# Score summation split between the tensor and vector engines, with smaller score buffers and one products semaphore

A Trainium2 kernel in raw Bass, reviewed for correctness before it was run.

## The reference

~~~python
import numpy as np
import jax
import jax.numpy as jnp
def _softmax(x, axis=-1):
    return jax.nn.softmax(x, axis=axis)
def _gelu(x):
    return jax.nn.gelu(x, approximate=True)
def _silu(x):
    return jax.nn.silu(x)
def _sigmoid(x):
    return jax.nn.sigmoid(x)
def _layernorm(x, axis=-1, eps=1e-05):
    m = jnp.mean(x, axis=axis, keepdims=True)
    v = jnp.var(x, axis=axis, keepdims=True)
    return (x - m) / jnp.sqrt(v + eps)
def _scatter_add(tgt, idx, src, axis=0):
    return tgt.at[idx].add(src)
def _segment_sum(src, seg, n):
    return jax.ops.segment_sum(src, seg, n)
kernel_name = 'mk_gnn_resnorm_d1_gnn_r8_9aa351'
def setup_inputs(seed: int=0):
    np.random.seed(seed)
    _w = jnp.asarray
    def _rec_inputs():
        import jax
        import jax.numpy as jnp
        _gk = jax.random.key(seed)
        x = -0.0003929 + 0.9999 * jax.random.normal(jax.random.fold_in(_gk, 1), (4096, 512), jnp.float32)
        src = jax.random.randint(jax.random.fold_in(_gk, 2), (131072,), 0, 4096, jnp.int32)
        dst = jnp.minimum((4096 * jax.random.uniform(jax.random.fold_in(_gk, 3), (131072,)) ** 2.0).astype(jnp.int32), 32767)
        _o = jnp.argsort(dst, stable=True)
        src = src[_o]
        dst = dst[_o]
        edge_attr_8 = -4.48278e-06 + 1.00019 * jax.random.normal(jax.random.fold_in(_gk, 12), (131072, 8), jnp.float32)
        return (x, src, dst, edge_attr_8)
    x, src, dst, edge_attr_8 = _rec_inputs()
    def _L0_gnn_setup():
        import jax, jax.numpy as jnp
        import numpy as np
        L, C, H, E = (4096, 512, 8, 131072)
        D = C // H
        HID = 1024
        EPS = 1e-05
        def _ln(x, g, b):
            mu = jnp.mean(x, axis=-1, keepdims=True)
            var = jnp.var(x, axis=-1, keepdims=True)
            return (x - mu) * jax.lax.rsqrt(var + EPS) * g + b
        def _sparse_attention(z, row, col, bias, Wq, bq, Wk, bk, Wv, bv, Wo, bo):
            q = (z @ Wq + bq).reshape(L, H, D)
            k = (z @ Wk + bk).reshape(L, H, D)
            v = (z @ Wv + bv).reshape(L, H, D)
            scale = 1.0 / jnp.sqrt(jnp.asarray(D, z.dtype))
            scores = jnp.einsum('ehd,ehd->eh', q[row], k[col]) * scale + bias
            m = jax.ops.segment_max(scores, row, num_segments=L)
            p = jnp.exp(scores - m[row])
            ssum = jax.ops.segment_sum(p, row, num_segments=L)
            alpha = p / ssum[row]
            out = jax.ops.segment_sum(alpha[:, :, None] * v[col], row, num_segments=L)
            return out.reshape(L, C) @ Wo + bo
        key = jax.random.key(seed)
        ks = jax.random.split(key, 12)
        s = 0.02
        inp = {'x': jax.random.normal(ks[0], (L, C), jnp.float32), 'row_index': jnp.sort(jax.random.randint(ks[1], (E,), 0, L)), 'col_index': jax.random.randint(ks[2], (E,), 0, L), 'att_bias': jax.random.normal(ks[3], (E, H), jnp.float32), 'Wq': jax.random.normal(ks[4], (C, C), jnp.float32) * s, 'bq': jnp.zeros((C,), jnp.float32), 'Wk': jax.random.normal(ks[5], (C, C), jnp.float32) * s, 'bk': jnp.zeros((C,), jnp.float32), 'Wv': jax.random.normal(ks[6], (C, C), jnp.float32) * s, 'bv': jnp.zeros((C,), jnp.float32), 'Wo': jax.random.normal(ks[7], (C, C), jnp.float32) * s, 'bo': jnp.zeros((C,), jnp.float32), 'ln1_g': jnp.ones((C,), jnp.float32), 'ln1_b': jnp.zeros((C,), jnp.float32), 'ln2_g': jnp.ones((C,), jnp.float32), 'ln2_b': jnp.zeros((C,), jnp.float32), 'W1': jax.random.normal(ks[8], (C, HID), jnp.float32) * s, 'b1': jnp.zeros((HID,), jnp.float32), 'W2': jax.random.normal(ks[9], (HID, C), jnp.float32) * s, 'b2': jnp.zeros((C,), jnp.float32)}
        return inp
    _L0_gnn_all = _L0_gnn_setup()
    _L0_gnn_in = {k: v for k, v in _L0_gnn_all.items() if k in ('Wq', 'bq', 'Wk', 'bk', 'Wv', 'bv', 'Wo', 'bo', 'ln1_g', 'ln1_b', 'ln2_g', 'ln2_b', 'W1', 'b1', 'W2', 'b2')}
    del _L0_gnn_all
    return {'x': x, 'src': src, 'dst': dst, 'edge_attr_8': edge_attr_8, 'L0_gnn_Wq': _L0_gnn_in['Wq'], 'L0_gnn_bq': _L0_gnn_in['bq'], 'L0_gnn_Wk': _L0_gnn_in['Wk'], 'L0_gnn_bk': _L0_gnn_in['bk'], 'L0_gnn_Wv': _L0_gnn_in['Wv'], 'L0_gnn_bv': _L0_gnn_in['bv'], 'L0_gnn_Wo': _L0_gnn_in['Wo'], 'L0_gnn_bo': _L0_gnn_in['bo'], 'L0_gnn_ln1_g': _L0_gnn_in['ln1_g'], 'L0_gnn_ln1_b': _L0_gnn_in['ln1_b'], 'L0_gnn_ln2_g': _L0_gnn_in['ln2_g'], 'L0_gnn_ln2_b': _L0_gnn_in['ln2_b'], 'L0_gnn_W1': _L0_gnn_in['W1'], 'L0_gnn_b1': _L0_gnn_in['b1'], 'L0_gnn_W2': _L0_gnn_in['W2'], 'L0_gnn_b2': _L0_gnn_in['b2']}
def reference(x, src, dst, edge_attr_8, L0_gnn_Wq, L0_gnn_bq, L0_gnn_Wk, L0_gnn_bk, L0_gnn_Wv, L0_gnn_bv, L0_gnn_Wo, L0_gnn_bo, L0_gnn_ln1_g, L0_gnn_ln1_b, L0_gnn_ln2_g, L0_gnn_ln2_b, L0_gnn_W1, L0_gnn_b1, L0_gnn_W2, L0_gnn_b2):
    import jax
    import jax.numpy as jnp
    def _L0_gnn_ref(x, att_bias, Wq, bq, Wk, bk, Wv, bv, Wo, bo, ln1_g, ln1_b, ln2_g, ln2_b, W1, b1, W2, b2, row_index, col_index):
        import jax, jax.numpy as jnp
        import numpy as np
        L, C, H, E = (4096, 512, 8, 131072)
        D = C // H
        HID = 1024
        EPS = 1e-05
        def _ln(x, g, b):
            mu = jnp.mean(x, axis=-1, keepdims=True)
            var = jnp.var(x, axis=-1, keepdims=True)
            return (x - mu) * jax.lax.rsqrt(var + EPS) * g + b
        def _sparse_attention(z, row, col, bias, Wq, bq, Wk, bk, Wv, bv, Wo, bo):
            q = (z @ Wq + bq).reshape(L, H, D)
            k = (z @ Wk + bk).reshape(L, H, D)
            v = (z @ Wv + bv).reshape(L, H, D)
            scale = 1.0 / jnp.sqrt(jnp.asarray(D, z.dtype))
            scores = jnp.einsum('ehd,ehd->eh', q[row], k[col]) * scale + bias
            m = jax.ops.segment_max(scores, row, num_segments=L)
            p = jnp.exp(scores - m[row])
            ssum = jax.ops.segment_sum(p, row, num_segments=L)
            alpha = p / ssum[row]
            out = jax.ops.segment_sum(alpha[:, :, None] * v[col], row, num_segments=L)
            return out.reshape(L, C) @ Wo + bo
        z = _ln(x, ln1_g, ln1_b)
        att = _sparse_attention(z, row_index, col_index, att_bias, Wq, bq, Wk, bk, Wv, bv, Wo, bo)
        x = x + att
        z = _ln(x, ln2_g, ln2_b)
        ff = jax.nn.silu(z @ W1 + b1) @ W2 + b2
        return x + ff
    x = _layernorm(x + _L0_gnn_ref(x, edge_attr_8, L0_gnn_Wq, L0_gnn_bq, L0_gnn_Wk, L0_gnn_bk, L0_gnn_Wv, L0_gnn_bv, L0_gnn_Wo, L0_gnn_bo, L0_gnn_ln1_g, L0_gnn_ln1_b, L0_gnn_ln2_g, L0_gnn_ln2_b, L0_gnn_W1, L0_gnn_b1, L0_gnn_W2, L0_gnn_b2, src, dst), axis=-1)
    return x
_drawn_inputs = setup_inputs
def setup_inputs(seed=0):
    import zlib
    import numpy as np
    out = dict(_drawn_inputs(seed))
    spreads = {'L0_gnn_bq': (0.0, 0.8),
     'L0_gnn_bk': (0.0, 2.0),
     'L0_gnn_bv': (0.0, 0.342),
     'L0_gnn_bo': (0.0, 0.1),
     'L0_gnn_ln1_g': (1.0, 0.6),
     'L0_gnn_ln1_b': (0.0, 0.8),
     'L0_gnn_ln2_g': (1.0, 0.6),
     'L0_gnn_ln2_b': (0.0, 0.8),
     'L0_gnn_b1': (0.0, 0.461),
     'L0_gnn_b2': (0.0, 0.1)}
    factors = {'L0_gnn_Wq': 8.0, 'L0_gnn_Wk': 8.0, 'edge_attr_8': 2.866}
    for name, (base, spread) in spreads.items():
        noise = np.random.default_rng([zlib.crc32(name.encode()), seed]).standard_normal(out[name].shape)
        drawn = base * np.exp(spread * noise) if base else spread * noise
        out[name] = jnp.asarray(drawn.astype(out[name].dtype))
    for name, factor in factors.items():
        out[name] = (out[name] * factor).astype(out[name].dtype)
    return out
~~~

## The kernel before

This version passed the check below.

Parts that the change does not touch are left out, as marked.

~~~python
from contextlib import ExitStack
import concourse.bass as bass
from concourse import mybir
F32 = mybir.dt.float32
BF16 = mybir.dt.bfloat16
I32 = mybir.dt.int32
I16 = mybir.dt.int16
ALU = mybir.AluOpType
ACT = mybir.ActivationFunctionType
AX = mybir.AxisListType
P = 128
HEADS = 8
GROUP = 8
SUB = GROUP // 2
STREAMS = 8
SIDE = STREAMS // 2
REC = 12
LO = 64
EPS = 1e-5
PAIRS = GROUP // 2
PEEL = 5
RING = 3
FRONT = PEEL * GROUP
PAD_BIAS = -3.0e38
FLOOR = -1.0e38
TINY = 1.0e-30
HBUF = 4
RESET_AT = 240
SEED = float(0x5F3759DF - (1 << 31))
WHOLE = 12582912.0
NO_COL = 1 << 20
def layer_kernel(nc, x, src, dst, edge_bias, Wq, bq, Wk, bk, Wv, bv, Wo, bo, ln1_g, ln1_b,
                 ln2_g, ln2_b, W1, b1, W2, b2, out):
    L, C = x.shape
    E = src.shape[0]
    HID = W1.shape[1]
    D = C // HEADS
    NT = L // P
    KT = C // P
    HT = HID // P
    HI = L // LO
    COLS = E // P
    STEPS = COLS // STREAMS
    SPI = STEPS // NT
    TB = COLS // P
    RPP = L // P
    NAREA = (E // GROUP + 6 * L) // PEEL
    NBLK = NAREA * PEEL
    SH = SUB * HEADS
    FOLD = P // SH
    PADN = 80
    SCALE = float(D) ** -0.5
# ... lines 53 to 56 left out
    srcT = nc.dram_tensor("srcT", [COLS, P], I16, kind="Internal").ap()
    hiT = nc.dram_tensor("hiT", [COLS, P], I16, kind="Internal").ap()
    records = nc.dram_tensor("records", [NBLK * GROUP, REC], F32, kind="Internal").ap()
    row_info = nc.dram_tensor("row_info", [L, 4], F32, kind="Internal").ap()
    row_key = nc.dram_tensor("row_key", [L], F32, kind="Internal").ap()
    bias_rows = nc.dram_tensor("bias_rows", [3, 3 * C], BF16, kind="Internal").ap()
    q_rows = nc.dram_tensor("q_rows", [L, C], F32, kind="Internal").ap()
    x_rows = nc.dram_tensor("x_rows", [L, 2 * C], F32, kind="Internal").ap()
    kv = nc.dram_tensor("kv", [L, 2 * C], F32, kind="Internal").ap()
    blocks = records.rearrange("(n g) r -> n (g r)", g=GROUP)
    areas = records.rearrange("(n g) r -> n (g r)", g=FRONT)
    with ExitStack() as ctx:
        def sb(name, shape, dt=F32):
            return ctx.enter_context(nc.sbuf_tensor(name, shape, dt))
        def sem(name):
            return ctx.enter_context(nc.semaphore(name))
        HALF = GROUP * 2 * C
        region_a = sb("region_a", [P, RING * HALF])
        KV = [region_a[:, r * HALF:(r + 1) * HALF].rearrange("p (s c) -> p s c", s=GROUP) for r in range(RING)]
# ... lines 76 to 97 left out
        REGION_C = 17536
# ... lines 99 to 131 left out
        info_sb = part(RPP * 4).rearrange("p (j w) -> p j w", w=4)
        rec_w = [part(STREAMS * REC).rearrange("p (s r) -> p s r", s=STREAMS) for _ in range(2)]
        rank_w, base_w = part(STREAMS), part(STREAMS)
        used_sort = pos_c[0]
        pos_c[0] = 0
        row_q = part(2 * C)
        rec_all = part(4 * FRONT * REC).rearrange("p (s r) -> p s r", r=REC)
        x_w = part(2 * C)
        turned_in, turned_out = part(C), part(C)
        att, z2n = turned_in, turned_in
        attT, z2T = turned_out, part(C)
        s_all, z2 = part(2 * C), part(C)
        hT = part(HID)
        prods = part(GROUP * C).rearrange("p (s c) -> p s c", s=GROUP)
        vw = part(GROUP * C).rearrange("p (s c) -> p s c", s=GROUP)
        scT_sb, vT_sb = part(2 * P), part(C)
        assert max(used_sort, pos_c[0]) <= REGION_C
        pos_i = [sb(f"pos_i{i}", [P, STREAMS], I32) for i in range(2)]
        part_i = sb("part_i", [P, 1], I32)
        part_f = sb("part_f", [P, 1])
        side_i = sb("side_i", [P, 1], I32)
        side_f = sb("side_f", [P, 1])
        ones_bf = sb("ones_bf", [3, P], BF16)
        ident = sb("ident", [P, P])
        fold = sb("fold", [P, SH])
        quarter_f = sb("quarter_f", [P, 1])
        quarter_i = sb("quarter_i", [P, 1], I32)
        eps_t = sb("eps_t", [P, 1])
        offs = sb("offs", [HI, 1])
        ng_f = sb("ng_f", [NT, 1])
        ng_i = sb("ng_i", [NT, 1], I32)
# ... lines 163 to 181 left out
        cols = [sb(f"cols{r}", [P, GROUP], I32) for r in range(RING)]
        out_idx = sb("out_idx", [P, 1], I32)
        sc = sb("sc", [P, GROUP + 1, HEADS])
        pr = sb("pr", [P, GROUP + 2, HEADS])
        m_run = sb("m_run", [P, HEADS])
        l_run = sb("l_run", [P, HEADS])
        l_inv = sb("l_inv", [P, HEADS])
        singles = [ctx.enter_context(nc.psum_tensor(f"bank{i}", [P, 512], F32)) for i in range(4)]
        wide_ps = [ctx.enter_context(nc.psum_tensor(f"wide{b}", [P, 2, 512], F32)) for b in range(2)]
        bank = [singles[0], wide_ps[1][:, 0, :], singles[1], singles[2], singles[3], wide_ps[0][:, 0, :], wide_ps[0][:, 1, :], wide_ps[1][:, 1, :]]
        hist_ps = bank[3][0:HI, :]
        count_ps = bank[0][:, 0:SIDE * LO]
        turn_ps = bank[2]
        rows_ps = bank[0][:, SIDE * LO:SIDE * LO + NT * 4]
        qkv_ps = [bank[3], bank[4], bank[3]]
        scT_ps, sc_ps = bank[0][:, 0:2 * P], bank[0][:, 2 * P:2 * P + 2 * SH]
        vT_ps, acc_ps = bank[1], bank[7]
        wo_ps, q_ps = turn_ps, bank[3]
        h_ps = bank[5:7]
        y_ps, pv_ps = h_ps[0], bank[4][:, 0:(GROUP - 4) * HEADS].rearrange("p (s h) -> p s h", h=HEADS)
        names = """kv00 kv01 kv02 kv03 kv10 kv11 kv12 kv13 kv20 kv21 kv22 kv23 more_loaded rec_loaded src_loaded edges_loaded weights_loaded consts_a pad_ready
            table_cleared bias_cut bias_out bias_in hist_in hist_turned keys_ready turned turned_sb turned_out onehots_free onehots_ready hist_done prefix_in
            prefix_out info_ready info_out keys_loaded srcb0 srcb1 srcb_used hit_ready g_done sel_free oh1_ready
            counted1 table_ready pos_ready rec_ready scat0 scat1 x_loaded stats1 std1 z1_ready z1_turned z1_sb x_out
            qkv_done qkv_sb qkv_out place_ready placed rows_ready ng_turned ng_ready ng_out phase1_dve phase1_act
            phase1_pe weights2 q_loaded xb_ready xb_loaded cols_ready cols_free row_ready prods_a prods_b scT_ready
            scT_sb_ready sc_summed sc_ready p_ready v_pair0 v_pair1 v_pair2 v_pair3 summed0 summed1 summed2 summed3 landed0 landed1 landed2 landed3 vT_sb_ready acc_ready acc_taken
            att_ready att_turned
            att_sb wo_done z2_ready z2_turned z2_sb h_done0 h_done1 h_act0 h_act1 h_ready0 h_ready1 y_done y_taken out_ready out_sent consts_c
            s_ready quiet restarted pool_held dve_held sp_held""".split()
        S = {n: sem(n) for n in names}
        SRCB = [S["srcb0"], S["srcb1"]]
        SCAT = [S["scat0"], S["scat1"]]
        DMA_COUNTS = [S[f"kv{r}{pair}"] for r in range(RING) for pair in range(PAIRS)] + [S["more_loaded"]]
        H_ACT, H_READY = [S["h_act0"], S["h_act1"]], [S["h_ready0"], S["h_ready1"]]
        H_DONE = [S["h_done0"], S["h_done1"]]
        LANDED = [S[f"landed{pair}"] for pair in range(PAIRS)]
        V_READY = [S[f"v_pair{pair}"] for pair in range(PAIRS)]
        SUMMED = [S[f"summed{pair}"] for pair in range(PAIRS)]
        PRODS = [S["prods_a"], S["prods_b"]]
        KVS = [[S[f"kv{h}{pair}"] for pair in range(PAIRS)] for h in range(RING)]
        block = ctx.enter_context(nc.Block())
        def load_count(eng, t):
            return eng.value_load(counts[0:1, bass.ds(t, 1)], min_val=3, max_val=NBLK)
        def count_after(eng, t):
            return load_count(eng, eng.snap(nc.s_assert_within(t + 1, 1, NT, skip_runtime_bounds_check_because="t is a tile")))
        def tiles(eng):
            if eng.engine == mybir.EngineType.PE:
                return nc.Fori(0, NT, engines=[eng.engine], hint_back_edge=True)
            return nc.Fori(0, NT, engines=[eng.engine], head_slot={eng.engine: 0})
        def further(eng, n, body):
            with eng.If(n > 3):
                with nc.Fori(3, n, engines=[eng.engine], head_slot={eng.engine: 0} if eng.engine == mybir.EngineType.PE else None) as i:
                    body(i)
            eng.nop()
        @block.sync
        def _(sp):
# ... lines 239 to 286 left out
            with tiles(sp) as it:
                sp.wait_ge(S["xb_ready"], it + 1)
                sp.dma_start(x_rows[bass.ts(it, P), :], xb_row).then_inc(S["x_out"], 16)
                for j in range(2, SPI):
# ... lines 291 to 302 left out
            with nc.allow_non_contiguous_dma(reason="one word a tile"):
                sp.wait_ge(S["ng_ready"], 1)
                sp.dma_start(counts[0:1, 0:NT], ng_i[:, :]).then_inc(S["ng_out"], 16)
            sp.wait_ge(S["phase1_pe"], 1)
            sp.wait_ge(S["phase1_dve"], 1)
            sp.dma_start(Wo_sb, Wo.rearrange("(k p) n -> p k n", p=P)).then_inc(S["weights2"], 16)
            sp.dma_start(W1_sb, W1.rearrange("(k p) n -> p k n", p=P)).then_inc(S["weights2"], 16)
            sp.dma_start(W2_sb, W2.rearrange("(k p) n -> p k n", p=P)).then_inc(S["weights2"], 16)
            sp.wait_ge(S["ng_out"], 16)
            ring, since, need, n_resets, count, coming = (
# ... lines 313 to 316 left out
            def arrived(r):
# ... lines 318 to 327 left out
                for pair in range(PAIRS):
                    sp.wait_ge(KVS[r][pair], sp.snap(need))
                    sp.sem_inc(LANDED[pair], 1)
                sp.sem_inc(S["cols_free"], 1)
# ... lines 332 to 346 left out
        def _(pool):
# ... lines 348 to 352 left out
            pool.iota(rid_i[:, :], pattern=[[1, LO]], base=0, channel_multiplier=LO).then_inc(S["consts_a"], 1)
            pool.memset(pad_rec[:, :, 0:HEADS], PAD_BIAS).then_inc(S["pad_ready"], 1)
            pool.memset(pad_rec[:, :, HEADS:HEADS + 1].bitcast(I32), NO_COL).then_inc(S["pad_ready"], 1)
            pool.memset(pad_rec[:, :, HEADS + 1:REC], 0.0).then_inc(S["pad_ready"], 1)
            pool.memset(rec_w[0][:, :, HEADS + 1:REC], 0.0).then_inc(S["consts_c"], 1)
            pool.memset(rec_w[1][:, :, HEADS + 1:REC], 0.0).then_inc(S["consts_c"], 1)
            pool.memset(region_a[:, used_early:], 0.0).then_inc(S["consts_c"], 1)
            pool.wait_ge(S["consts_c"], 3)
# ... lines 361 to 374 left out
            pool.wait_ge(S["ng_out"], 16)
            pool.wait_ge(S["phase1_pe"], 1)
            pool.wait_ge(S["rows_ready"], 1)
            names = "groups now ring side off page_left late pages since n_resets n_late n_row n_sent n_x count ahead left".split()
# ... lines 379 to 383 left out
            def take_rows(to, of):
                pool.tensor_copy(to, of).then_inc(S["row_ready"], 1)
                pool.reg_add(n_row, n_row, 1)
                hold(S["row_ready"], pool.snap(n_row))
            def load_tile(u):
                pool.indirect_dma_start(rec_all[:, u * FRONT:(u + 1) * FRONT, :].rearrange("p s r -> p (s r)"), None, areas,
                                        bass.IndirectOffsetOnAxis(ap=row_w[:, 1:2].bitcast(I32), axis=0)).then_inc(S["rec_loaded"], 16)
                pool.indirect_dma_start(row_q[:, u * C:(u + 1) * C], None, q_rows,
                                        bass.IndirectOffsetOnAxis(ap=row_w[:, 0:1].bitcast(I32), axis=0)).then_inc(S["q_loaded"], 16)
            def load_x(u):
                take_rows(row_x[:, :], tile_row(u)[:, 0:1])
                pool.indirect_dma_start(x_w, None, x_rows, bass.IndirectOffsetOnAxis(ap=row_x[:, 0:1], axis=0)).then_inc(S["xb_loaded"], 16)
            def send(u):
                pool.indirect_dma_start(out, bass.IndirectOffsetOnAxis(ap=out_idx[:, 0:1], axis=0), s_all[:, u * C:(u + 1) * C], None).then_inc(S["out_sent"], 16)
            def tile_row(u):
                return row_all[:, u, :].rearrange("p a w -> p (a w)").bitcast(I32)
            def late_page(t):
                take_rows(row_l[:, :].bitcast(I32), tile_row(bass.ds(t, 1)))
                with pool.If(pool.snap(pages) > 0):
                    pool.tensor_scalar(page[:, :], page[:, :], 1.0, None, ALU.add).then_inc(S["row_ready"], 1)
                with pool.Else():
                    pool.memset(page[:, :], 1.0).then_inc(S["row_ready"], 1)
                pool.reg_add(pages, pages, 1)
                pool.reg_add(n_row, n_row, 1)
                hold(S["row_ready"], pool.snap(n_row))
                pool.tensor_scalar(past[:, :], row_l[:, 2:3], page[:, 0:1], float(NAREA - 1), ALU.is_le, ALU.mult).then_inc(S["row_ready"], 1)
                pool.reg_add(n_row, n_row, 1)
                hold(S["row_ready"], pool.snap(n_row))
                pool.tensor_scalar(area_i[:, :], row_l[:, 1:2].bitcast(I32), page[:, 0:1], past[:, 0:1], ALU.add, ALU.max).then_inc(S["row_ready"], 1)
                pool.reg_add(n_row, n_row, 1)
                hold(S["row_ready"], pool.snap(n_row))
# ... lines 415 to 437 left out
            def take_cols(r, of):
                pool.tensor_copy(cols[r][:, :], rec_all[:, bass.ds(pool.snap(of, min_val=0, max_val=4 * FRONT - GROUP), GROUP), HEADS].bitcast(I32)
                                 ).then_inc(S["cols_ready"], 1)
            def gathers(r):
                if r == 0:
# ... lines 443 to 530 left out
        def _(act):
# ... lines 532 to 590 left out
            def take_scT():
                act.wait_ge(S["scT_ready"], now)
                act.wait_ge(S["sc_summed"], groups)
                act.copy(scT_sb, scT_ps).then_inc(S["scT_sb_ready"], 1)
            def take_vT():
                act.wait_ge(SUMMED[3], now)
                act.wait_ge(S["acc_ready"], groups)
                act.copy(vT_sb, vT_ps[:, :]).then_inc(S["vT_sb_ready"], 1)
            def exponents():
                act.wait_ge(S["sc_ready"], now)
                act.activation(pv_ps, sc[:, 3:GROUP - 1, :], ACT.Exp)
                act.activation(pr[:, 0:GROUP + 1, :], sc[:, :, :], ACT.Exp).then_inc(S["p_ready"], 1)
                act.drain()
            def weigh(pair, reg, freed, t=None, first=False):
                v_part = region_a[:, bass.ds(act.snap(reg, min_val=0, max_val=(RING - 1) * HALF), HALF)].rearrange("p (s c) -> p s c", s=GROUP)
                act.wait_ge(SUMMED[pair], freed)
                for s in (2 * pair, 2 * pair + 1):
                    if s == 1:
# ... lines 609 to 613 left out
                    for hd in range(HEADS):
                        of = slice(hd * D, (hd + 1) * D)
                        last = act.activation(vw[:, s, of], v_part[:, s, C + hd * D:C + (hd + 1) * D], ACT.Copy, scale=pr[:, s + 1, hd:hd + 1])
                last.then_inc(V_READY[pair], 1)
            def turn_att(k):
                act.wait_ge(S["att_turned"], k)
# ... lines 620 to 683 left out
        def _(dve):
# ... lines 685 to 787 left out
            with tiles(dve) as it:
                def step(j):
# ... lines 790 to 811 left out
                    dve.wait_ge(SCAT[b], (it * (SPI // 2) + j // 2) * 16 * STREAMS)
                    dve.tensor_tensor(pos_i[b][:, :], base_w[:, :], rank_w[:, :], ALU.add).then_inc(S["pos_ready"], 1)
                dve.wait_ge(S["x_loaded"], it * 16 + 16)
                dve.bn_stats(stats[:, :], x_in)
# ... lines 816 to 818 left out
                dve.tensor_tensor(xb_row[:, 0:C], x_in, bo_all, ALU.add)
                dve.tensor_tensor(xb_row[:, C:2 * C], x_in, b2_all, ALU.add).then_inc(S["xb_ready"], 1)
                step(0)
                dve.wait_ge(S["std1"], it + 1)
# ... lines 823 to 849 left out
            dve.memset(counts, 3)
            dve.tensor_reduce(ng_f[:, :], turn_ps[0:NT, 0:P], AX.X, ALU.max)
            dve.drain()
            dve.tensor_scalar(ng_i[:, :], ng_f[:, :], 3.0, None, ALU.max).then_inc(S["ng_ready"], 1)
            dve.drain().then_inc(S["phase1_dve"], 1)
            dve.wait_ge(S["ng_out"], 16)
            dve.wait_ge(S["qkv_out"], 32 * NT)
            groups, now, at, was, off, front, page_left, late, count, coming, q_at, older, oldest, sent, bias_at = (dve.alloc_register(f"dve_{n}") for n in (
                "groups", "now", "at", "was", "off", "front", "page_left", "late", "count", "coming", "q_at", "older", "oldest", "sent", "bias_at"))
            for r in (groups, at, was, off, front, late, q_at, older, oldest, sent):
                dve.reg_mov(r, 0)
            dve.reg_mov(now, 1)
            for sem_of in ("v_pair1", "v_pair2"):
                dve.sem_inc(S[sem_of], RING)
            dve.sem_inc(S["s_ready"], 1)
            dve.sem_inc(S["acc_taken"], 2)
            def slots(reg):
                return region_a[:, bass.ds(dve.snap(reg, min_val=0, max_val=(RING - 1) * HALF), HALF)].rearrange("p (s c) -> p s c", s=GROUP)
            def heads(ap):
                return ap.rearrange("p (h d) -> p h d", h=HEADS)
            def products():
                kv_in = slots(at)
                dve.wait_ge(S["scT_ready"], groups)
                for pair in range(PAIRS):
                    of = slice(2 * pair, 2 * pair + 2)
                    dve.wait_ge(LANDED[pair], now)
                    last = dve.tensor_tensor(prods[:, of, :], kv_in[:, of, 0:C],
                                             q_ps[:, :].unsqueeze(1).broadcast_to([P, 2, C]), ALU.mult)
                    if pair % 2:
                        last.then_inc(PRODS[pair // 2], 1)
            def weigh():
                kv_in = slots(was)
                dve.wait_ge(S["p_ready"], groups)
                for s in range(2, GROUP - 2, 2):
                    dve.wait_ge(SUMMED[s // 2], groups)
                    dve.tensor_tensor(vw[:, s:s + 2, :].rearrange("p s (h d) -> p s h d", h=HEADS),
                                      kv_in[:, s:s + 2, C:2 * C].rearrange("p s (h d) -> p s h d", h=HEADS),
                                      pv_ps[:, s - 2:s, :].unsqueeze(3).broadcast_to([P, 2, HEADS, D]),
                                      ALU.mult).then_inc(V_READY[s // 2], 1)
            def scale():
                dve.wait_ge(S["acc_ready"], groups)
                dve.tensor_tensor(heads(acc_ps[:, :]), heads(acc_ps[:, :]), pr[:, 0, :].unsqueeze(2).broadcast_to([P, HEADS, D]),
                                  ALU.mult).then_inc(S["acc_taken"], 1)
            def add_weights():
                dve.tensor_tensor(pr[:, GROUP + 1, :], l_run[:, :], pr[:, 0, :], ALU.mult)
                dve.drain()
                dve.tensor_reduce(l_run[:, :], pr[:, 1:GROUP + 2, :].rearrange("p s h -> p h s"), AX.X, ALU.add)
            def first_weights():
                dve.tensor_reduce(l_run[:, :], pr[:, 1:GROUP + 1, :].rearrange("p s h -> p h s"), AX.X, ALU.add)
            def finish(k):
                dve.tensor_scalar(l_inv[:, :], l_run[:, :], TINY, None, ALU.max)
                dve.drain()
                dve.reciprocal(l_inv[:, :], l_inv[:, :])
                dve.drain()
                dve.wait_ge(S["z2_turned"], k)
                dve.wait_ge(S["acc_ready"], groups)
                dve.tensor_tensor(heads(att), heads(acc_ps[:, :]), l_inv[:, :].unsqueeze(2).broadcast_to([P, HEADS, D]), ALU.mult).then_inc(S["att_ready"], 1)
                dve.drain().then_inc(S["acc_taken"], 1)
            def softmax(bias):
                dve.wait_ge(S["sc_summed"], groups)
                dve.tensor_tensor(sc[:, 1:GROUP + 1, :], sc_ps.rearrange("p (s h) -> p s h", s=GROUP), bias, ALU.add)
                dve.drain()
                dve.tensor_reduce(m_run[:, :], sc[:, :, :].rearrange("p s h -> p h s"), AX.X, ALU.max)
                dve.drain()
                dve.tensor_tensor(sc[:, :, :], sc[:, :, :], m_run[:, :].unsqueeze(1).broadcast_to([P, GROUP + 1, HEADS]),
                                  ALU.subtract).then_inc(S["sc_ready"], 1)
                dve.drain()
            def silu(k, a):
                of = slice(a * HID // 2, (a + 1) * HID // 2)
                dve.wait_ge(H_ACT[a], k)
                dve.scalar_tensor_tensor(hT[:, of], h_ps[a][:, :], 1.0, hT[:, of], ALU.add, ALU.mult).then_inc(H_READY[a], 1)
            def summed(reg):
                return s_all[:, bass.ds(dve.snap(reg, min_val=0, max_val=C), C)]
            def take_y(k, s_w):
                dve.wait_ge(S["y_done"], k + 1)
                dve.tensor_tensor(s_w, s_w, y_ps[:, :], ALU.add).then_inc(S["y_taken"], 1)
                dve.drain()
            def last_norm(u, s_w):
# ... lines 928 to 935 left out
            def inverse_root(of):
                dve.tensor_scalar(var_w[:, :], mv[:, 2 * of + 1:2 * of + 2], EPS, None, ALU.add)
                dve.drain()
                dve.tensor_scalar(root[:, :].bitcast(I32), var_w[:, :].bitcast(I32), -0.5, SEED, ALU.mult, ALU.add)
                for three in (3.0, 12.0, 768.0):
                    dve.drain()
                    dve.scalar_tensor_tensor(root_t[:, :], root[:, :], var_w[:, 0:1], root[:, :], ALU.mult, ALU.mult)
                    dve.drain()
                    dve.scalar_tensor_tensor(root[:, :], root_t[:, :], -three, root[:, :], ALU.add, ALU.mult)
                dve.drain()
                dve.tensor_scalar(rstd[:, of:of + 1], root[:, :], 2.0 ** -13, None, ALU.mult)
                dve.drain()
            def middle(k):
                dve.wait_ge(S["xb_loaded"], k * 16)
                dve.wait_ge(S["wo_done"], k)
                dve.tensor_tensor(z2, wo_ps[:, :], x_w[:, 0:C], ALU.add)
                dve.drain()
                dve.bn_stats(stats[:, :], z2)
# ... lines 954 to 958 left out
            def residual(s_w):
                dve.tensor_tensor(s_w, z2, x_w[:, C:2 * C], ALU.add).then_inc(S["s_ready"], 1)
                dve.drain()
            def body(t, stage):
                if stage == 0:
                    hold(S["q_loaded"], t * 16 + 16)
                    dve.tensor_copy(q_ps[:, :], row_q[:, bass.ds(dve.snap(q_at, min_val=0, max_val=C), C)])
                    dve.drain()
                products()
                if stage == 0:
                    with dve.If(t > 0):
                        weigh()
                        scale()
                        add_weights()
                        dve.drain()
                    with dve.If(t > 2):
                        dve.reg_add(oldest, oldest, 1)
                        silu(dve.snap(oldest), 1)
                    dve.memset(sc[:, 0, :], FLOOR)
                else:
                    weigh()
                    dve.tensor_copy(sc[:, 0, :], m_run[:, :])
                if stage == 1:
                    with dve.If(t > 2):
                        take_y(dve.snap(oldest), summed(dve.snap(dve.snap(q_at) * -1 + C)))
                    with dve.If(t > 0):
                        finish(t)
                    first_weights()
                    dve.drain()
                if stage == 2:
                    scale()
                    add_weights()
                    with dve.If(t > 1):
                        silu(dve.snap(older), 0)
                    dve.drain()
# ... lines 994 to 997 left out
                dve.reg_add(groups, groups, 1)
                dve.reg_add(now, now, 1)
                dve.reg_mov(was, at)
                dve.reg_mov(at, dve.snap(dve.snap(dve.snap(at) + HALF) % (RING * HALF)))
                if stage == 2:
                    dve.reg_mov(coming, count_after(dve, t))
                if stage < 3:
                    page_in = rec_all[:, bass.ds(dve.snap(front, min_val=0, max_val=FRONT), FRONT), 0:HEADS]
                    softmax(page_in[:, stage * GROUP:(stage + 1) * GROUP, :])
                else:
# ... lines 1008 to 1010 left out
                    with dve.If(dve.snap(page_left) < 1):
                        dve.reg_mov(off, dve.snap(dve.snap(late) + 2 * FRONT))
                        dve.reg_mov(late, dve.snap(dve.snap(late) * -1 + FRONT))
                        dve.reg_mov(page_left, PEEL)
                    softmax(rec_all[:, bass.ds(dve.snap(bias_at, min_val=0, max_val=4 * FRONT - GROUP), GROUP), 0:HEADS])
                if stage == 0:
                    with dve.If(t > 1):
# ... lines 1018 to 1068 left out
        def _(pe):
# ... lines 1070 to 1096 left out
            pe.wait_ge(S["prefix_in"], 1)
            pe.matmul(turn_ps[0:HI, 0:1], triT[0:HI, 0:HI], offs[:, :], start=True, stop=True).then_inc(S["prefix_out"], 1)
            pe.wait_ge(S["info_ready"], 1)
            pe.matmul(bank[0][:, 0:SIDE * LO + NT * 4], zeros_bf[:, 0:P], zeros_bf[:, 0:SIDE * LO + NT * 4], start=True, stop=True)
# ... lines 1101 to 1107 left out
            with tiles(pe) as it:
                def place():
                    pe.wait_ge(S["place_ready"], it + 1)
                    pe.matmul(rows_ps, place_oh, tile_info[:, :, :].rearrange("p t w -> p (t w)"), start=False, stop=True,
                              skip_group_check=True).then_inc(S["placed"], 1)
                def step(j):
                    st = it * SPI + j
# ... lines 1115 to 1128 left out
                def project(w):
                    pe.wait_ge(S["qkv_sb"], it * 3 + w // 2)
                    pe.matmul(qkv_ps[w][:, :], ones_bf[:, :], bias_bf[:, w * C:(w + 1) * C], start=True, stop=False)
                    for c in range(KT):
                        last = pe.matmul(qkv_ps[w][:, :], zT1[:, c * P:(c + 1) * P], Wqkv[:, w, c, :],
# ... lines 1134 to 1137 left out
                for c in range(KT):
                    last = pe.transpose(turn_ps[:, c * P:(c + 1) * P], z1[:, c * P:(c + 1) * P], ident[:, :])
                last.then_inc(S["z1_turned"], 1)
                for j in range(1, SPI):
# ... lines 1142 to 1148 left out
            pe.wait_ge(S["z1_sb"], NT)
            pe.transpose(turn_ps[0:NT, 0:P], widest, ident[:, :]).then_inc(S["ng_turned"], 1)
            pe.wait_ge(S["qkv_done"], 3 * NT)
            pe.sem_inc(S["phase1_pe"], 1)
            pe.wait_ge(S["qkv_sb"], 3 * NT)
            pe.wait_ge(S["sel_free"], STEPS + 1)
            pe.wait_ge(S["ng_out"], 16)
            groups, now, ahead, count, coming, older, oldest = (pe.alloc_register(f"pe_{n}") for n in ("groups", "now", "ahead", "count", "coming", "older", "oldest"))
            pe.reg_mov(older, 0)
            pe.reg_mov(oldest, 0)
            pe.reg_mov(groups, 0)
            pe.reg_mov(now, 1)
            pe.reg_mov(ahead, RING)
            for sem_of in ("y_taken", "y_done", "z2_turned", "acc_ready", "summed0", "summed1", "summed2", "summed3"):
                pe.sem_inc(S[sem_of], 1)
            prod_cols = prods.rearrange("p s (h j i) -> p i (s h) j", h=HEADS, j=FOLD)
            def sum_d(a):
                if a == 0:
                    pe.wait_ge(S["scT_sb_ready"], groups)
                    pe.wait_ge(S["sc_ready"], groups)
                pe.wait_ge(PRODS[a], now)
                for i in range(D // FOLD):
                    last = pe.matmul(scT_ps[:, a * P:(a + 1) * P], prod_cols[:, i, a * SH:(a + 1) * SH], ident[:, :],
                                     start=i == 0, stop=i == D // FOLD - 1, is_transpose=True)
                if a == 1:
                    last.then_inc(S["scT_ready"], 1)
            def turn_scores():
                pe.wait_ge(S["scT_sb_ready"], now)
                for a in range(2):
                    last = pe.matmul(sc_ps[:, a * SH:(a + 1) * SH], scT_sb[:, a * P:(a + 1) * P], fold[:, :], start=True, stop=True)
                last.then_inc(S["sc_summed"], 1)
            def sum_v(pair):
                if pair == 0:
                    pe.wait_ge(S["vT_sb_ready"], groups)
                pe.wait_ge(V_READY[pair], ahead)
                for s in (2 * pair, 2 * pair + 1):
                    for c in range(KT):
                        last = pe.matmul(vT_ps[:, c * P:(c + 1) * P], vw[:, s, c * P:(c + 1) * P], ident[:, :],
                                         start=s == 0 and c == 0, stop=s == GROUP - 1, is_transpose=True,
                                         skip_group_check=True)
                last.then_inc(SUMMED[pair], 1)
            def turn_sum(first=False):
                pe.wait_ge(S["vT_sb_ready"], groups)
                pe.wait_ge(S["acc_taken"], groups)
                for c in range(KT):
                    last = pe.matmul(acc_ps[:, c * P:(c + 1) * P], vT_sb[:, c * P:(c + 1) * P], ident[:, :],
                                     start=first and c == 0, stop=c == KT - 1, is_transpose=True, skip_group_check=True)
                last.then_inc(S["acc_ready"], 1)
            def turn_att(k):
                pe.wait_ge(S["att_ready"], k)
                for c in range(KT):
                    last = pe.transpose(turn_ps[:, c * P:(c + 1) * P], att[:, c * P:(c + 1) * P], ident[:, :])
                last.then_inc(S["att_turned"], 1)
            def out_proj(k):
                pe.wait_ge(S["weights2"], 48)
                pe.wait_ge(S["att_sb"], k)
                for c in range(KT):
                    last = pe.matmul(wo_ps[:, :], attT[:, c * P:(c + 1) * P], Wo_sb[:, c, :], start=c == 0, stop=c == KT - 1)
                last.then_inc(S["wo_done"], 1)
            def turn_z2(k):
                pe.wait_ge(S["z2_ready"], k)
                for c in range(KT):
                    last = pe.transpose(turn_ps[:, c * P:(c + 1) * P], z2n[:, c * P:(c + 1) * P], ident[:, :])
                last.then_inc(S["z2_turned"], 1)
            def up(k, a):
# ... lines 1214 to 1218 left out
                        last = pe.matmul(h_ps[m // 4][:, (m % 4) * P:(m % 4 + 1) * P], W1_sb[:, c, m * P:(m + 1) * P],
                                         z2T[:, c * P:(c + 1) * P], start=c == 0, stop=c == KT - 1)
                last.then_inc(H_DONE[a], 1)
            def down(k, a):
                pe.wait_ge(H_READY[a], k)
                for m in range(a * HT // 2, (a + 1) * HT // 2):
                    last = pe.matmul(y_ps[:, :], hT[:, m * P:(m + 1) * P], W2_sb[:, m, :], start=m == 0, stop=m == HT - 1)
                if a == 1:
                    last.then_inc(S["y_done"], 1)
            def body(t, stage):
                if stage == 1:
                    with pe.If(t > 1):
                        pe.reg_add(older, older, 1)
                        turn_z2(pe.snap(older))
                    pe.nop()
                sum_d(0)
                if stage == 0:
                    with pe.If(t > 0):
                        turn_sum()
                    sum_d(1)
                    turn_scores()
                    with pe.If(t > 0):
                        sum_v(0)
                        sum_v(1)
                        sum_v(2)
                        sum_v(3)
                        with pe.If(t > 2):
                            pe.reg_add(oldest, oldest, 1)
                            down(pe.snap(oldest), 0)
                    with pe.If(t > 2):
                        down(pe.snap(oldest), 1)
                    pe.nop()
                else:
                    if stage == 1:
                        with pe.If(t > 0):
                            turn_sum()
                    else:
                        turn_sum(stage == 2)
                    sum_d(1)
                    turn_scores()
                    sum_v(0)
                    sum_v(1)
                    if stage == 2:
                        pe.reg_mov(coming, count_after(pe, t))
                    sum_v(2)
                    sum_v(3)
                if stage == 1:
                    with pe.If(t > 1):
                        up(pe.snap(older), 0)
                if stage == 2:
                    with pe.If(t > 1):
                        up(pe.snap(older), 1)
                if stage == 1:
                    with pe.If(t > 0):
                        turn_att(t)
                if stage == 2:
                    with pe.If(t > 0):
                        out_proj(t)
                for r in (groups, now, ahead):
                    pe.reg_add(r, r, 1)
            pe.reg_mov(coming, load_count(pe, 0))
# ... lines 1280 to 1284 left out
            turn_sum()
            for pair in range(PAIRS):
                sum_v(pair)
            for r in (groups, now):
                pe.reg_add(r, r, 1)
            turn_sum()
# ... lines 1291 to 1304 left out
_INS = ["x", "src", "dst", "edge_attr_8"] + ["L0_gnn_" + n for n in (
    "Wq", "bq", "Wk", "bk", "Wv", "bv", "Wo", "bo", "ln1_g", "ln1_b", "ln2_g", "ln2_b", "W1", "b1", "W2", "b2")]
def kernel(**inputs):
# ... lines 1308 to 1313 left out
    for name in _INS:
        a = _np.ascontiguousarray(inputs[name])
        arrays[f"in_{name}_dram"] = a
        args.append(nc.dram_tensor(f"in_{name}_dram", a.shape, _mybir.dt.from_np(a.dtype), kind="ExternalInput").ap())
    shape = inputs["x"].shape
    args.append(nc.dram_tensor("out_0_dram", shape, _mybir.dt.float32, kind="ExternalOutput").ap())
# ... lines 1320 to 1323 left out
~~~

## The change

The dot products of the eight edge slots in a group were all summed by accumulated PE transposes, an ACT copy and a fold matmul. The change keeps that path for the first four slots and lets the vector engine sum the other four with one `tensor_reduce` straight into the second half of `sc_ps`. This halves the transposes and the ACT copy, shrinks `scT_ps` and `scT_sb`, and needs only one semaphore from the products to PE. The reduction sits before the wait on `sc_summed` so that it overlaps the PE path.

~~~diff
--- before.py
+++ after.py
@@ -143,9 +143,9 @@
         s_all, z2 = part(2 * C), part(C)
         hT = part(HID)
         prods = part(GROUP * C).rearrange("p (s c) -> p s c", s=GROUP)
         vw = part(GROUP * C).rearrange("p (s c) -> p s c", s=GROUP)
-        scT_sb, vT_sb = part(2 * P), part(C)
+        scT_sb, vT_sb = part(P), part(C)
         assert max(used_sort, pos_c[0]) <= REGION_C
         pos_i = [sb(f"pos_i{i}", [P, STREAMS], I32) for i in range(2)]
         part_i = sb("part_i", [P, 1], I32)
         part_f = sb("part_f", [P, 1])
@@ -193,9 +193,9 @@
         count_ps = bank[0][:, 0:SIDE * LO]
         turn_ps = bank[2]
         rows_ps = bank[0][:, SIDE * LO:SIDE * LO + NT * 4]
         qkv_ps = [bank[3], bank[4], bank[3]]
-        scT_ps, sc_ps = bank[0][:, 0:2 * P], bank[0][:, 2 * P:2 * P + 2 * SH]
+        scT_ps, sc_ps = bank[0][:, 0:P], bank[0][:, P:P + 2 * SH]
         vT_ps, acc_ps = bank[1], bank[7]
         wo_ps, q_ps = turn_ps, bank[3]
         h_ps = bank[5:7]
         y_ps, pv_ps = h_ps[0], bank[4][:, 0:(GROUP - 4) * HEADS].rearrange("p (s h) -> p s h", h=HEADS)
@@ -203,9 +203,9 @@
             table_cleared bias_cut bias_out bias_in hist_in hist_turned keys_ready turned turned_sb turned_out onehots_free onehots_ready hist_done prefix_in
             prefix_out info_ready info_out keys_loaded srcb0 srcb1 srcb_used hit_ready g_done sel_free oh1_ready
             counted1 table_ready pos_ready rec_ready scat0 scat1 x_loaded stats1 std1 z1_ready z1_turned z1_sb x_out
             qkv_done qkv_sb qkv_out place_ready placed rows_ready ng_turned ng_ready ng_out phase1_dve phase1_act
-            phase1_pe weights2 q_loaded xb_ready xb_loaded cols_ready cols_free row_ready prods_a prods_b scT_ready
+            phase1_pe weights2 q_loaded xb_ready xb_loaded cols_ready cols_free row_ready prods_ready scT_ready
             scT_sb_ready sc_summed sc_ready p_ready v_pair0 v_pair1 v_pair2 v_pair3 summed0 summed1 summed2 summed3 landed0 landed1 landed2 landed3 vT_sb_ready acc_ready acc_taken
             att_ready att_turned
             att_sb wo_done z2_ready z2_turned z2_sb h_done0 h_done1 h_act0 h_act1 h_ready0 h_ready1 y_done y_taken out_ready out_sent consts_c
             s_ready quiet restarted pool_held dve_held sp_held""".split()
@@ -217,9 +217,8 @@
         H_DONE = [S["h_done0"], S["h_done1"]]
         LANDED = [S[f"landed{pair}"] for pair in range(PAIRS)]
         V_READY = [S[f"v_pair{pair}"] for pair in range(PAIRS)]
         SUMMED = [S[f"summed{pair}"] for pair in range(PAIRS)]
-        PRODS = [S["prods_a"], S["prods_b"]]
         KVS = [[S[f"kv{h}{pair}"] for pair in range(PAIRS)] for h in range(RING)]
         block = ctx.enter_context(nc.Block())
         def load_count(eng, t):
             return eng.value_load(counts[0:1, bass.ds(t, 1)], min_val=3, max_val=NBLK)
@@ -874,10 +873,10 @@
                     of = slice(2 * pair, 2 * pair + 2)
                     dve.wait_ge(LANDED[pair], now)
                     last = dve.tensor_tensor(prods[:, of, :], kv_in[:, of, 0:C],
                                              q_ps[:, :].unsqueeze(1).broadcast_to([P, 2, C]), ALU.mult)
-                    if pair % 2:
-                        last.then_inc(PRODS[pair // 2], 1)
+                    if pair == 1:
+                        last.then_inc(S["prods_ready"], 1)
             def weigh():
                 kv_in = slots(was)
                 dve.wait_ge(S["p_ready"], groups)
                 for s in range(2, GROUP - 2, 2):
@@ -905,8 +904,10 @@
                 dve.wait_ge(S["acc_ready"], groups)
                 dve.tensor_tensor(heads(att), heads(acc_ps[:, :]), l_inv[:, :].unsqueeze(2).broadcast_to([P, HEADS, D]), ALU.mult).then_inc(S["att_ready"], 1)
                 dve.drain().then_inc(S["acc_taken"], 1)
             def softmax(bias):
+                dve.tensor_reduce(sc_ps[:, SH:], prods[:, SUB:, :].rearrange("p s (h d) -> p (s h) d", h=HEADS), AX.X, ALU.add)
+                dve.drain()
                 dve.wait_ge(S["sc_summed"], groups)
                 dve.tensor_tensor(sc[:, 1:GROUP + 1, :], sc_ps.rearrange("p (s h) -> p s h", s=GROUP), bias, ALU.add)
                 dve.drain()
                 dve.tensor_reduce(m_run[:, :], sc[:, :, :].rearrange("p s h -> p h s"), AX.X, ALU.max)
@@ -974,8 +975,9 @@
                     with dve.If(t > 2):
                         dve.reg_add(oldest, oldest, 1)
                         silu(dve.snap(oldest), 1)
                     dve.memset(sc[:, 0, :], FLOOR)
+                    dve.drain()
                 else:
                     weigh()
                     dve.tensor_copy(sc[:, 0, :], m_run[:, :])
                 if stage == 1:
@@ -1160,24 +1162,19 @@
             pe.reg_mov(now, 1)
             pe.reg_mov(ahead, RING)
             for sem_of in ("y_taken", "y_done", "z2_turned", "acc_ready", "summed0", "summed1", "summed2", "summed3"):
                 pe.sem_inc(S[sem_of], 1)
-            prod_cols = prods.rearrange("p s (h j i) -> p i (s h) j", h=HEADS, j=FOLD)
-            def sum_d(a):
-                if a == 0:
-                    pe.wait_ge(S["scT_sb_ready"], groups)
-                    pe.wait_ge(S["sc_ready"], groups)
-                pe.wait_ge(PRODS[a], now)
+            prod_cols = prods[:, 0:SUB, :].rearrange("p s (h j i) -> p i (s h) j", h=HEADS, j=FOLD)
+            def sum_d():
+                pe.wait_ge(S["scT_sb_ready"], groups)
+                pe.wait_ge(S["sc_ready"], groups)
+                pe.wait_ge(S["prods_ready"], now)
                 for i in range(D // FOLD):
-                    last = pe.matmul(scT_ps[:, a * P:(a + 1) * P], prod_cols[:, i, a * SH:(a + 1) * SH], ident[:, :],
-                                     start=i == 0, stop=i == D // FOLD - 1, is_transpose=True)
-                if a == 1:
-                    last.then_inc(S["scT_ready"], 1)
+                    last = pe.matmul(scT_ps, prod_cols[:, i, :], ident[:, :], start=i == 0, stop=i == D // FOLD - 1, is_transpose=True)
+                last.then_inc(S["scT_ready"], 1)
             def turn_scores():
                 pe.wait_ge(S["scT_sb_ready"], now)
-                for a in range(2):
-                    last = pe.matmul(sc_ps[:, a * SH:(a + 1) * SH], scT_sb[:, a * P:(a + 1) * P], fold[:, :], start=True, stop=True)
-                last.then_inc(S["sc_summed"], 1)
+                pe.matmul(sc_ps[:, 0:SH], scT_sb, fold[:, :], start=True, stop=True).then_inc(S["sc_summed"], 1)
             def sum_v(pair):
                 if pair == 0:
                     pe.wait_ge(S["vT_sb_ready"], groups)
                 pe.wait_ge(V_READY[pair], ahead)
@@ -1230,13 +1227,12 @@
                     with pe.If(t > 1):
                         pe.reg_add(older, older, 1)
                         turn_z2(pe.snap(older))
                     pe.nop()
-                sum_d(0)
+                sum_d()
                 if stage == 0:
                     with pe.If(t > 0):
                         turn_sum()
-                    sum_d(1)
                     turn_scores()
                     with pe.If(t > 0):
                         sum_v(0)
                         sum_v(1)
@@ -1253,9 +1249,8 @@
                         with pe.If(t > 0):
                             turn_sum()
                     else:
                         turn_sum(stage == 2)
-                    sum_d(1)
                     turn_scores()
                     sum_v(0)
                     sum_v(1)
                     if stage == 2:
~~~

## The check

The check is the build for the chip, then a run in the instruction-level simulator with its race detector on. The run must end, and the outputs must be finite and agree with the reference within bounds. The ways it can end:

A. it passes
B. a data race: two accesses to the same memory (SBUF, PSUM or DRAM) that nothing orders, a PSUM bank conflict among them
C. a semaphore race: a wait that different increments can meet, or an increment or clear that is not ordered with a wait and can change what the wait sees
D. deadlock or hang: instructions wait on each other for ever, whether the build finds the cycle, the simulator stops, or the run times out
E. NaN or inf turns up in an output or on the way
F. wrong values: finite, but they differ from the reference by more than the check allows
G. a read of memory that was never written or still holds another tile's data, or an access out of bounds
H. the build refuses the kernel: no space, an operand or instruction that the hardware rules do not allow, or a check of the builder such as low-precision accumulation
I. the chip stops the program with an error

## The review, before the run

**Bank 0, the place of least trust.** `scT_ps, sc_ps = bank[0][:, 0:P], bank[0][:, P:P + 2 * SH]` keeps both in one 2 KiB bank: columns 0–127 and 128–191. Bank 0 now has four kinds of access per group besides the DVE read of `sc_ps` in the bias add:
- PE `sum_d` writes columns 0–127.
- ACT `act.copy(scT_sb, scT_ps)` reads columns 0–127.
- PE `turn_scores` writes columns 128–159.
- DVE `tensor_reduce(sc_ps[:, SH:], ...)` writes columns 160–191.

Before the change these accesses formed a chain: `scT_ready`, `scT_sb_ready`, `sc_summed`, then the DVE read, then the next products. DVE touched the bank only after `dve.wait_ge(S["sc_summed"], groups)`. The new reduction stands in front of that wait.

Other waits that might order it, for body g:
- `prods_ready` is raised at pair 1, so it starts PE. It does not hold DVE.
- `weigh` waits for `SUMMED` at g. With one seeded count and one `sum_v` per body from body 1, bodies up to g-1 supply that count.
- `p_ready` at g covers exponents of groups up to g-1.
- `scale` and `finish` wait for `acc_ready` at g. The seed is 1 and `turn_sum` first runs in body 2, so this needs `turn_sum` of body g. PE issues that after `sum_d` but before `turn_scores`. It therefore orders `sum_d` against the reduction, but neither the ACT copy nor `turn_scores`.
- In bodies 0 and 1 (t = 0, stages 0 and 1) there is no `scale` or `finish`, so even `sum_d` is unordered.

So in every group the DVE write and the PE write of `turn_scores` are unordered in one bank over all 128 partitions. No visible wait orders the ACT read against it either. The columns are disjoint, but the Trainium skill's PSUM page says a collision is by bank and 32-partition quadrant, not by address.

The overlap is realistic. The reduction covers 32 × 64 = 2048 elements per partition, about 2 µs at one element per cycle. It starts two products after `sum_d` was released in body 0.

**Same-engine order on `prods[:, SUB:]`.** DVE writes it in pairs 2 and 3 and reads it in the reduction. The added drain covers stage 0. Stages 1 and 2 already end in a drain. Stage 3 is left out, and its four lines fit the same pattern. The drain after the reduction covers the read of `sc_ps`.

**Reuse of `prods` by PE.** `dve.wait_ge(S["scT_ready"], groups)` still holds the next products until `sum_d` has read slots 0–3. Safe.

**Counts.** `prods_ready` rises once per group and PE waits for `now`, which starts at 1. `scT_ready` and `sc_summed` keep one increment per group. Safe.

**Deadlock.** `sum_d` now finishes before `turn_sum`, so `scT_ready` comes earlier. DVE gains no wait. No new cycle.

**Shapes.** SH is 32, FOLD is 4, and `prod_cols[:, i, :]` is 32 × 4 = 128 columns over 16 trips. `fold` is [128, 32]. The reduction's `(s h)` order matches the `p (s h)` view in `softmax`, and the strides 512 and 64 merge. Safe.

**Accumulate bits.** `turn_scores` with `start=True` clears bits in the whole bank but leaves data, so the DVE half survives. `sum_d` starts its own group each time. Safe in values.

**Numerics and space.** Everything is fp32, only the order of the sum differs, and the buffers shrink. DVE writes PSUM in a 4-byte dtype. Safe.

What could make it pass is a detector that compares only bytes, since the columns are disjoint. Every other phase-2 buffer has its own bank or a serial handover, which suggests the bank rule is enforced.

Chances: A 0.19, B 0.71, C 0.01, D 0.02, E 0.01, F 0.03, G 0.01, H 0.01, I 0.01.

Forecast: B

## The result

The version failed with a data race.

~~~text
PsumBankConflict: PSUM bank conflict (core 0): DVE WRITE(bank0) and the earlier PE WRITE(bank0) both use PSUM bank 0, partitions 0-31, and nothing orders them: the earlier instruction is PE instruction #3753 and engine DVE is only synchronized with PE instructions through #3736. Two engines may not access one 2048-byte PSUM bank within the same 32-partition quadrant at the same time, reads included and whether or not their bytes overlap (here partitions 0-127 on PE and 0-127 on DVE): the bank is one single-ported RAM per partition and the hardware does not arbitrate. On trn2 the NEFF runs to completion and NRT reports TRAINIUM_NC_ERROR_TYPE_PSUM_COLLISION (NRT_EXEC_COMPLETED_WITH_ERR, code 1004), a colliding read can return corrupted data and a colliding Activation or DVE write is mostly dropped; measured for every pairing of a PE write, an Activation read or write and a DVE read or write in one block, clean across quadrants and across banks. Order the two with a semaphore wait, or put them on different banks. (neuron-cc's scheduler fences such pairs, in a pass concourse does not run; Tile serializes the accesses to each PSUM bank.)
Prior Instruction I-3805 :  PE Matmult wait:S[scT_sb_ready]>=R[PE_pe_now] out=[dt.float32@bank0_set+128:[[512, 128], [1, 32]]] in=[dt.float32@fold_set:[[32, 128], [1, 32]], dt.float32@region_c_set+16256:[[17536, 128], [1, 128]]] start_tensor_calc=True stop_tensor_calc=True tile_size=(128, 128) tile_position=(0, 0)  update:S[sc_summed]++1
Current Instruction I-2814 : DVE TensorReduce out=[dt.float32@bank0_set+160:[[512, 128], [1, 32]]] in=[dt.float32@region_c_set+10112:[[17536, 128], [64, 32], [1, 64]]] op=AluOpType.add axis=AxisListType.X 
~~~

## The repair

A later version passed the same check. Against the failing version:

~~~diff
--- before.py
+++ after.py
@@ -188,19 +188,19 @@
         l_inv = sb("l_inv", [P, HEADS])
         singles = [ctx.enter_context(nc.psum_tensor(f"bank{i}", [P, 512], F32)) for i in range(4)]
         wide_ps = [ctx.enter_context(nc.psum_tensor(f"wide{b}", [P, 2, 512], F32)) for b in range(2)]
         bank = [singles[0], wide_ps[1][:, 0, :], singles[1], singles[2], singles[3], wide_ps[0][:, 0, :], wide_ps[0][:, 1, :], wide_ps[1][:, 1, :]]
         hist_ps = bank[3][0:HI, :]
         count_ps = bank[0][:, 0:SIDE * LO]
         turn_ps = bank[2]
         rows_ps = bank[0][:, SIDE * LO:SIDE * LO + NT * 4]
         qkv_ps = [bank[3], bank[4], bank[3]]
-        scT_ps, sc_ps = bank[0][:, 0:P], bank[0][:, P:P + 2 * SH]
+        scT_ps, sc_ps = bank[0][:, 0:P], bank[0][:, P:P + SH]
         vT_ps, acc_ps = bank[1], bank[7]
         wo_ps, q_ps = turn_ps, bank[3]
         h_ps = bank[5:7]
         y_ps, pv_ps = h_ps[0], bank[4][:, 0:(GROUP - 4) * HEADS].rearrange("p (s h) -> p s h", h=HEADS)
         names = """kv00 kv01 kv02 kv03 kv10 kv11 kv12 kv13 kv20 kv21 kv22 kv23 more_loaded rec_loaded src_loaded edges_loaded weights_loaded consts_a pad_ready
             table_cleared bias_cut bias_out bias_in hist_in hist_turned keys_ready turned turned_sb turned_out onehots_free onehots_ready hist_done prefix_in
             prefix_out info_ready info_out keys_loaded srcb0 srcb1 srcb_used hit_ready g_done sel_free oh1_ready
             counted1 table_ready pos_ready rec_ready scat0 scat1 x_loaded stats1 std1 z1_ready z1_turned z1_sb x_out
             qkv_done qkv_sb qkv_out place_ready placed rows_ready ng_turned ng_ready ng_out phase1_dve phase1_act
@@ -899,22 +899,24 @@
                 dve.tensor_scalar(l_inv[:, :], l_run[:, :], TINY, None, ALU.max)
                 dve.drain()
                 dve.reciprocal(l_inv[:, :], l_inv[:, :])
                 dve.drain()
                 dve.wait_ge(S["z2_turned"], k)
                 dve.wait_ge(S["acc_ready"], groups)
                 dve.tensor_tensor(heads(att), heads(acc_ps[:, :]), l_inv[:, :].unsqueeze(2).broadcast_to([P, HEADS, D]), ALU.mult).then_inc(S["att_ready"], 1)
                 dve.drain().then_inc(S["acc_taken"], 1)
             def softmax(bias):
-                dve.tensor_reduce(sc_ps[:, SH:], prods[:, SUB:, :].rearrange("p s (h d) -> p (s h) d", h=HEADS), AX.X, ALU.add)
-                dve.drain()
+                far = sc[:, SUB + 1:, :]
+                dve.tensor_reduce(far, prods[:, SUB:, :].rearrange("p s (h d) -> p s h d", h=HEADS), AX.X, ALU.add)
+                dve.drain()
+                dve.tensor_tensor(far, far, bias[:, SUB:, :], ALU.add)
                 dve.wait_ge(S["sc_summed"], groups)
-                dve.tensor_tensor(sc[:, 1:GROUP + 1, :], sc_ps.rearrange("p (s h) -> p s h", s=GROUP), bias, ALU.add)
+                dve.tensor_tensor(sc[:, 1:SUB + 1, :], sc_ps.rearrange("p (s h) -> p s h", s=SUB), bias[:, 0:SUB, :], ALU.add)
                 dve.drain()
                 dve.tensor_reduce(m_run[:, :], sc[:, :, :].rearrange("p s h -> p h s"), AX.X, ALU.max)
                 dve.drain()
                 dve.tensor_tensor(sc[:, :, :], sc[:, :, :], m_run[:, :].unsqueeze(1).broadcast_to([P, GROUP + 1, HEADS]),
                                   ALU.subtract).then_inc(S["sc_ready"], 1)
                 dve.drain()
             def silu(k, a):
                 of = slice(a * HID // 2, (a + 1) * HID // 2)
                 dve.wait_ge(H_ACT[a], k)
@@ -1167,19 +1169,19 @@
             def sum_d():
                 pe.wait_ge(S["scT_sb_ready"], groups)
                 pe.wait_ge(S["sc_ready"], groups)
                 pe.wait_ge(S["prods_ready"], now)
                 for i in range(D // FOLD):
                     last = pe.matmul(scT_ps, prod_cols[:, i, :], ident[:, :], start=i == 0, stop=i == D // FOLD - 1, is_transpose=True)
                 last.then_inc(S["scT_ready"], 1)
             def turn_scores():
                 pe.wait_ge(S["scT_sb_ready"], now)
-                pe.matmul(sc_ps[:, 0:SH], scT_sb, fold[:, :], start=True, stop=True).then_inc(S["sc_summed"], 1)
+                pe.matmul(sc_ps, scT_sb, fold[:, :], start=True, stop=True).then_inc(S["sc_summed"], 1)
             def sum_v(pair):
                 if pair == 0:
                     pe.wait_ge(S["vT_sb_ready"], groups)
                 pe.wait_ge(V_READY[pair], ahead)
                 for s in (2 * pair, 2 * pair + 1):
                     for c in range(KT):
                         last = pe.matmul(vT_ps[:, c * P:(c + 1) * P], vw[:, s, c * P:(c + 1) * P], ident[:, :],
                                          start=s == 0 and c == 0, stop=s == GROUP - 1, is_transpose=True,
                                          skip_group_check=True)
~~~

## Which parts matter

Each of these was run through the same check:

- only the part of the repair at lines 197 to 197 (from `scT_ps, sc_ps = bank[0][:, 0:P], bank[0][:, P:P + 2 * SH]`) of the failing version: was refused by the build ("AssertionError: tensor_reduce output free size mismatch: expected 32 elements per partition for axis=X, but output has 0 elements. Input shape: (128, 32, 64), output shape: (128, 0) /   line 682, in layer_kernel: @block.vector /   line 1040, in _: body(t, stage)")
- only the part of the repair at lines 908 to 911 (from `dve.tensor_reduce(sc_ps[:, SH:], prods[:, SUB:, :].rearrange("p s (h d`) of the failing version: was refused by the build ("AssertionError: tensor_tensor free size mismatch: AP[0] has 32 elements per partition, AP[1] has 64 elements per partition /   line 682, in layer_kernel: @block.vector /   line 1042, in _: body(t, stage)")
- only the part of the repair at lines 1176 to 1176 (from `pe.matmul(sc_ps[:, 0:SH], scT_sb, fold[:, :], start=True, stop=True).t`) of the failing version: was refused by the build ("AssertionError: matmul output free dimension mismatch: expected 32 (rhs free dimension), but got 64 /   line 1070, in layer_kernel: @block.tensor /   line 1278, in _: body(t, stage)")
- the repair without its part at lines 197 to 197 (from `scT_ps, sc_ps = bank[0][:, 0:P], bank[0][:, P:P + 2 * SH]`) of the failing version: was refused by the build ("AssertionError: tensor_tensor free size mismatch: AP[0] has 32 elements per partition, AP[1] has 64 elements per partition /   line 682, in layer_kernel: @block.vector /   line 1042, in _: body(t, stage)")
- the repair without its part at lines 908 to 911 (from `dve.tensor_reduce(sc_ps[:, SH:], prods[:, SUB:, :].rearrange("p s (h d`) of the failing version: was refused by the build ("AssertionError: tensor_reduce output free size mismatch: expected 32 elements per partition for axis=X, but output has 0 elements. Input shape: (128, 32, 64), output shape: (128, 0) /   line 682, in layer_kernel: @block.vector /   line 1040, in _: body(t, stage)")
- the repair without its part at lines 1176 to 1176 (from `pe.matmul(sc_ps[:, 0:SH], scT_sb, fold[:, :], start=True, stop=True).t`) of the failing version: passed the check

## Why

**The fault.** Three lines make it together:
- `scT_ps, sc_ps = bank[0][:, 0:P], bank[0][:, P:P + 2 * SH]` puts both score buffers in PSUM bank 0.
- `dve.tensor_reduce(sc_ps[:, SH:], prods[:, SUB:, :].rearrange("p s (h d) -> p (s h) d", h=HEADS), AX.X, ALU.add)` makes DVE write that bank.
- `dve.wait_ge(S["sc_summed"], groups)` stands after the reduction instead of before it.

PE is meanwhile free to run `sum_d` and then `turn_scores` for the same group. `prods_ready` is raised at pair 1, while DVE still has pairs 2 and 3 to multiply. `turn_scores` waits only for `scT_sb_ready`, which ACT raises. No visible wait makes DVE wait for `turn_scores` before the reduction, and nothing visible that DVE does after raising `prods_ready` holds `turn_scores` of the same group.

SH is 32 and P is 128. `turn_scores` writes columns 128–159 and the reduction writes columns 160–191. The tool prints exactly these starts: `bank0_set+128` for PE and `bank0_set+160` for DVE. The bytes are disjoint, but bank and partitions are the same, so the message is a bank conflict.

In this run the matmul came first and the reduction second. Nothing made DVE wait for the matmul: "only synchronized with PE instructions through #3736", while the matmul is #3753. The gap of 17 equals the D // FOLD = 16 transposes of `sum_d` plus this matmul. That would fit a group in which no `turn_sum` or `scale` ran between, but the numbering is not explained, so the trip stays open.

Before the change the same two buffers shared bank 0 without harm. In the visible phase-2 code DVE touched the bank only after `sc_summed`, and PE's next `sum_d` waited for `sc_ready`.

**The repair.** The part at lines 908 to 911 removes the race. The reduction now writes `far = sc[:, SUB + 1:, :]`, which is in SBUF. DVE's only access to `sc_ps` is the bias add for the first SUB slots, and it comes after the wait on `sc_summed`. This restores the old serial handover of bank 0, so it is a cure and not a silencing. It also takes away the unordered pair with ACT's `act.copy(scT_sb, scT_ps)`, which no visible wait ordered either.

The part at line 197 narrows `sc_ps` to SH columns. By itself it orders nothing. It makes the view `sc_ps.rearrange("p (s h) -> p s h", s=SUB)` hold 32 elements.

The runs show that these two parts need each other. With lines 908 to 911 but without line 197, the build refused 32 elements against 64. With line 197 but without lines 908 to 911, the build refused an output of 0 elements. No run therefore shows either one alone against the race detector; the split of roles comes from reading the code.

The part at line 1176 has nothing to do with the fault: the repair without it passed. `sc_ps[:, 0:SH]` and the narrowed `sc_ps` are the same 32 columns.

A smaller repair would be to move `dve.wait_ge(S["sc_summed"], groups)` above the `tensor_reduce` (not run). It would order the reduction after `sum_d`, the ACT copy and `turn_scores`, at the cost of the overlap. Placing the second half of the scores in SBUF keeps the overlap.

The added drain after the FLOOR `memset`, the `prods_ready` counts and the smaller `scT_sb` stay in the version that passed. None of them orders the two accesses.

**Not settled.** The evidence does not show in which group the check stopped, nor whether the two accesses would have overlapped in time there.

## On a chip

Yes, whenever the two accesses overlap in time: the Trainium skill's page "PSUM — Partial Sum Buffer" says two engines in one bank and quadrant raise `PSUM_COLLISION` (status 1004) even at disjoint columns, and that a colliding VectorE write is mostly dropped, which could leave stale scores for slots 4–7. The tool message says the same. How often they would overlap in this kernel is not shown.

## The review in hindsight

The review was right, and named the pair that the tool reported: the reduction into `sc_ps[:, SH:]` against the `turn_scores` matmul. The deciding step was to list every engine's access to bank 0, notice that "The new reduction stands in front of that wait", and then test several of the earlier DVE waits by count. The finding that `acc_ready` at g reaches `turn_sum`, which PE issues before `turn_scores`, closed the wait that comes nearest to ordering the two.

One weak spot is the support offered for the bank rule: "Every other phase-2 buffer has its own bank or a serial handover" was stated without quoting lines for those buffers. The 0.19 for a pass rested on a detector that compares only bytes, although ending B of the check names a PSUM bank conflict, and the skill's rule that the review cites makes disjoint columns no defence on a chip.

## What to carry to other kernels

When work moves to another engine, list who touches each PSUM bank, not each column range, and for every pair on different engines find a wait that orders it. A write placed ahead of an existing semaphore wait to gain overlap loses the order that wait gave it, unless another wait gives the same order. If two engines must run at the same time, consider SBUF or another bank for the second one's result, and check again what orders the other readers and writers of that place; in the repair here, SBUF with only the bank-0 read left behind the wait passed.
